# Row degrees of the second and third row groups taken partly from the transposed blocks already on chip, with an early PSUM collection and a reused sum buffer

A Trainium2 kernel in raw Bass, reviewed for correctness before it was run.

## The reference

~~~python
import numpy as np
import jax
import jax.numpy as jnp
def _softmax(x, axis=-1):
    return jax.nn.softmax(x, axis=axis)
def _gelu(x):
    return jax.nn.gelu(x, approximate=True)
def _silu(x):
    return jax.nn.silu(x)
def _sigmoid(x):
    return jax.nn.sigmoid(x)
def _layernorm(x, axis=-1, eps=1e-05):
    m = jnp.mean(x, axis=axis, keepdims=True)
    v = jnp.var(x, axis=axis, keepdims=True)
    return (x - m) / jnp.sqrt(v + eps)
def _scatter_add(tgt, idx, src, axis=0):
    return tgt.at[idx].add(src)
def _segment_sum(src, seg, n):
    return jax.ops.segment_sum(src, seg, n)
kernel_name = 'mk_adj_resnorm_d1_adj_r2_9b4b28'
def setup_inputs(seed: int=0):
    np.random.seed(seed)
    _w = jnp.asarray
    def _rec_inputs():
        import jax
        import jax.numpy as jnp
        _gk = jax.random.key(seed)
        x = -0.0005207 + 1.001 * jax.random.normal(jax.random.fold_in(_gk, 1), (4096, 128), jnp.float32)
        _a = jax.random.bernoulli(jax.random.fold_in(_gk, 2), 0.000976562, (4096, 4096))
        _a = jnp.logical_or(_a, jnp.eye(4096, dtype=bool))
        _af = _a.astype(jnp.float32)
        _af = _af * jax.random.uniform(jax.random.fold_in(_gk, 3), (4096, 4096), jnp.float32, 0.05, 1)
        adj = _af
        return (x, adj)
    x, adj = _rec_inputs()
    def _L0_gnn_setup():
        import jax, jax.numpy as jnp
        import numpy as np
        N, IN_DIM, HID = (4096, 128, 128)
        def _gcn_layer(x, adj, W, b):
            d_inv_sqrt = (jnp.sum(adj, axis=1) + 1e-09) ** (-0.5)
            msg = d_inv_sqrt[:, None] * adj * d_inv_sqrt[None, :] @ x
            return jax.nn.relu(msg @ W + b)
        key = jax.random.key(seed)
        ks = jax.random.split(key, 9)
        feature_x = jax.random.normal(ks[0], (N, IN_DIM), dtype=jnp.float32)
        spatial_x = jax.random.normal(ks[1], (N, IN_DIM), dtype=jnp.float32)
        adj = jax.random.uniform(ks[2], (N, N), dtype=jnp.float32)
        s_in = 1.0 / np.sqrt(IN_DIM)
        s_hid = 1.0 / np.sqrt(2 * HID)
        W_f = jax.random.uniform(ks[3], (IN_DIM, HID), dtype=jnp.float32, minval=-s_in, maxval=s_in)
        b_f = jax.random.uniform(ks[4], (HID,), dtype=jnp.float32, minval=-s_in, maxval=s_in)
        W_s = jax.random.uniform(ks[5], (IN_DIM, HID), dtype=jnp.float32, minval=-s_in, maxval=s_in)
        b_s = jax.random.uniform(ks[6], (HID,), dtype=jnp.float32, minval=-s_in, maxval=s_in)
        W_att = jax.random.uniform(ks[7], (2 * HID, 1), dtype=jnp.float32, minval=-s_hid, maxval=s_hid)
        b_att = jax.random.uniform(ks[8], (1,), dtype=jnp.float32, minval=-s_hid, maxval=s_hid)
        return {'feature_x': feature_x, 'spatial_x': spatial_x, 'adj': adj, 'W_f': W_f, 'b_f': b_f, 'W_s': W_s, 'b_s': b_s, 'W_att': W_att, 'b_att': b_att}
    _L0_gnn_all = _L0_gnn_setup()
    _L0_gnn_in = {k: v for k, v in _L0_gnn_all.items() if k in ('spatial_x', 'W_f', 'b_f', 'W_s', 'b_s', 'W_att', 'b_att')}
    del _L0_gnn_all
    return {'x': x, 'adj': adj, 'L0_gnn_spatial_x': _L0_gnn_in['spatial_x'], 'L0_gnn_W_f': _L0_gnn_in['W_f'], 'L0_gnn_b_f': _L0_gnn_in['b_f'], 'L0_gnn_W_s': _L0_gnn_in['W_s'], 'L0_gnn_b_s': _L0_gnn_in['b_s'], 'L0_gnn_W_att': _L0_gnn_in['W_att'], 'L0_gnn_b_att': _L0_gnn_in['b_att']}
def reference(x, adj, L0_gnn_spatial_x, L0_gnn_W_f, L0_gnn_b_f, L0_gnn_W_s, L0_gnn_b_s, L0_gnn_W_att, L0_gnn_b_att):
    import jax
    import jax.numpy as jnp
    def _L0_gnn_ref(feature_x, spatial_x, adj, W_f, b_f, W_s, b_s, W_att, b_att):
        import jax, jax.numpy as jnp
        import numpy as np
        N, IN_DIM, HID = (4096, 128, 128)
        def _gcn_layer(x, adj, W, b):
            d_inv_sqrt = (jnp.sum(adj, axis=1) + 1e-09) ** (-0.5)
            msg = d_inv_sqrt[:, None] * adj * d_inv_sqrt[None, :] @ x
            return jax.nn.relu(msg @ W + b)
        H_f = _gcn_layer(feature_x, adj, W_f, b_f)
        H_s = _gcn_layer(spatial_x, adj, W_s, b_s)
        H_cat = jnp.concatenate([H_f, H_s], axis=1)
        attn = jax.nn.sigmoid(H_cat @ W_att + b_att)
        return attn * H_f + (1.0 - attn) * H_s
    x = _layernorm(x + _L0_gnn_ref(x, L0_gnn_spatial_x, adj, L0_gnn_W_f, L0_gnn_b_f, L0_gnn_W_s, L0_gnn_b_s, L0_gnn_W_att, L0_gnn_b_att), axis=-1)
    return x
_drawn_inputs = setup_inputs
def setup_inputs(seed=0):
    import zlib
    import numpy as np
    out = dict(_drawn_inputs(seed))
    spreads = {}
    factors = {'L0_gnn_b_f': 3.271, 'L0_gnn_b_s': 2.998, 'L0_gnn_W_att': 5.685}
    for name, (base, spread) in spreads.items():
        noise = np.random.default_rng([zlib.crc32(name.encode()), seed]).standard_normal(out[name].shape)
        drawn = base * np.exp(spread * noise) if base else spread * noise
        out[name] = jnp.asarray(drawn.astype(out[name].dtype))
    for name, factor in factors.items():
        out[name] = (out[name] * factor).astype(out[name].dtype)
    return out
~~~

## The kernel before

This version passed the check below.

~~~python
from contextlib import ExitStack
import concourse.bass as bass
from concourse import mybir
ALU = mybir.AluOpType
ACT = mybir.ActivationFunctionType
AX = mybir.AxisListType
F32 = mybir.dt.float32
F32R = mybir.dt.float32r
P = 128
IB = 512
GT = 4
RAWS = 3
SPLITS = 3
NATS = 3
YRING = 8
ROWS = 12
PIECED = 2
def plan(T):
    G = T // GT
    runs, items = [], []
    def spread(gs, tiles):
        new = [len(runs) + i for i in range(len(gs))]
        runs.extend((g, tiles, i) for i, g in enumerate(gs))
        items.extend([(e, t) for e in new] for t in tiles)
    def column(gs, tiles, pairs=4):
        new = [len(runs) + i for i in range(len(gs))]
        runs.extend((g, tiles, i % pairs) for i, g in enumerate(gs))
        blocks = [(e, t) for e in new for t in tiles]
        items.extend(blocks[i:i + 4] for i in range(0, len(blocks), 4))
    low_gs, high_gs = list(range(4)), list(range(4, G))
    for tiles in ([0, 1], [2, 3]):
        spread(low_gs, tiles)
        column(high_gs, tiles)
    for s in range(1, G - 2):
        tiles = list(range(s * GT, (s + 1) * GT))
        if s < G - 3:
            spread(low_gs, tiles)
            column(high_gs, tiles)
        else:
            column(high_gs[2:] + low_gs + high_gs[:2], tiles, 3)
    first = len(runs)
    s6, s7 = list(range((G - 2) * GT, (G - 1) * GT)), list(range((G - 1) * GT, T))
    runs.extend((g, s6 + s7, g % 3) for g in range(G))
    order = [(0, s6), (1, s6), (0, s7), (1, s7)] + [(g, s) for g in range(2, G) for s in (s6, s7)]
    items.extend([(first + g, t) for t in s] for g, s in order)
    return runs, items
def build(nc, At, adj, xs_in, W_f, W_s, b_f, b_s, W_att, b_att, out):
    N = adj.shape[0]
    F = W_f.shape[0]
    H = W_f.shape[1]
    H2 = 2 * H
    T = N // P
    G = T // GT
    assert F == P and H == P and T % GT == 0 and G == 8
    runs, items = plan(T)
    K = len(items)
    FINAL = K - 2 * G
    FIRST_LAST = len(runs) - G
    BLK = GT * IB
    assert K == T * G // GT
    def sweeps(k):
        order, i = [], 0
        while i < GT:
            n = i
            while n < GT and items[k][n][0] == items[k][i][0]:
                n += 1
            order += [(j, half) for half in range(2) for j in range(i, n)]
            i = n
        return order
    done_no, last_signal, end_item = {}, {}, {}
    for k in range(K):
        for j, half in sweeps(k):
            e, t = items[k][j]
            if t == runs[e][1][-1]:
                done_no[e, half] = len(done_no) + 1
                last_signal[k] = ("half", len(done_no))
                end_item[e] = k
        j, half = sweeps(k)[-1]
        e, t = items[k][j]
        if t != runs[e][1][-1]:
            last_signal[k] = ("early", 1 + sum(s == "early" for s, n in last_signal.values()))
    evac_order = sorted(range(len(runs)), key=lambda e: done_no[e, 0])
    evac_no = {e: i for i, e in enumerate(evac_order)}
    ends = [end_item[FIRST_LAST + g] for g in range(G)]
    def same_pair_before(e):
        return max((evac_no[d] for d in range(e) if runs[d][2] == runs[e][2]), default=None)
    def same_group_before(e):
        return max((evac_no[d] for d in range(e) if runs[d][0] == runs[e][0]), default=None)
    BY_COLUMN = [G - 2, G - 1]
    FULL = (G - 2) * GT
    OWN_COLUMNS = 2 * G
    parts = {k: [] for k in range(K)}
    for k, r in [(0, 0), (1, 1), (5, 3), (8, 4), (9, 5), (10, 6), (11, 7)]:
        parts[k] = [2 * r, 2 * r + 1]
    parts[3], parts[4] = [4], [5]
    for n, k in zip(range(16, 24), [13, 14, 15, 16, 16, 17, 17, 18]):
        parts[k].append(n)
    for n in range(24, 36):
        parts[n - 5].append(n)
    for n in range(36, 2 * FULL):
        parts[31 + (n - 36) * 8 // 11].append(n)
    for i in range(2 * GT):
        parts[FINAL - 8 + i * 6 // 8].append(2 * FULL + i)
    def tile_of(n):
        return n // 2 if n < 2 * FULL else FULL + n - 2 * FULL
    def last_part(r):
        return 2 * r + 1 if r < FULL else 2 * FULL + r - FULL
    def summed_blocks(k):
        return [j for j, (e, t) in enumerate(items[k])
                if OWN_COLUMNS <= k < FINAL and runs[e][0] in BY_COLUMN]
    def blocks_summed(k):
        return sum(len(summed_blocks(i)) for i in range(k + 1))
    SHARED = [0, 1, 3]
    X_AFTER = {6: 1, 12: 2, 20: 3, 28: 4, 36: 5, 39: 6, 43: 7}
    EVACUATE_FIRST = [k for k in range(K) if k < 2 * G or k in (17, 25, 33)]
    COLLECT = FINAL - 6
    def y_position(r):
        whole = next(k for k in range(K) if last_part(r) in parts[k])
        s = r // GT
        if s < 2:
            return whole
        free = (s - 1) * G + 2
        return max(whole, free) if r < FULL else max(whole, free, COLLECT + 4)
    y_at = {k: [] for k in range(K)}
    for r in range(T):
        y_at[y_position(r)].append(r)
    H_F, H_S, H_ALL = slice(0, H), slice(H, H2), slice(0, H2)
    DIF = slice(H2, H2 + F)
    L_MIX, L_JOIN, L_SQUARE, L_NORM = 4, 5, 6, 7
    TAIL = G - 1
    PAIRS = [range(u, u + 2) for u in range((G - 1) * GT, T, 2)]
    def group_at(k, lag):
        return next((g for g in range(G) if FINAL + (ends[g] - FINAL) + lag == k), None)
    At_v = At.rearrange("(k p c) -> k p c", p=P, c=BLK)
    adj_v = adj.rearrange("(r p) (h c) -> r h p c", p=P, h=2)
    adj_ends = adj.rearrange("(r p) (q c) -> r p q c", p=P, q=4)[:, :, 0::3, :]
    xs_v = xs_in.rearrange("(m p t f) -> m p t f", p=P, t=GT, f=H2)
    out_v = out.rearrange("(r p) f -> r p f", p=P)
    bf_v = b_f.rearrange("(a h) -> a h", a=1).to_broadcast([P, H])
    bs_v = b_s.rearrange("(a h) -> a h", a=1).to_broadcast([P, H])
    watt_v = W_att.rearrange("h a -> a h").to_broadcast([P, H2])
    batt_v = b_att.rearrange("(a h) -> a h", a=1).to_broadcast([P, 1])
    with ExitStack() as ctx:
        def sb(name, shape, dt=F32):
            return ctx.enter_context(nc.sbuf_tensor(name, shape, dt))
        def ps(name, shape, dt=F32):
            return ctx.enter_context(nc.psum_tensor(name, shape, dt))
        def sem(name):
            return ctx.enter_context(nc.semaphore(name))
        raw = sb("raw", [P, RAWS, BLK])
        nat = sb("nat", [P, NATS, N // 2])
        Ah = sb("Ah", [P, SPLITS, BLK], F32R)
        Al = sb("Al", [P, SPLITS, BLK], F32R)
        acc = sb("acc", [P, G, 2, IB])
        Yh = sb("Yh", [P, YRING, H2], F32R)
        Yl = sb("Yl", [P, YRING, H2], F32R)
        xs = sb("xs", [P, T, H2])
        rs = sb("rs", [P, T, 2])
        rs0 = sb("rs0", [P, 2, 5])
        S = sb("S", [P, len(BY_COLUMN), IB])
        ones = sb("ones", [P, 1])
        dg = sb("dg", [P, T])
        D = sb("D", [P, T])
        mhalf = sb("mhalf", [P, GT])
        epsc = sb("epsc", [P, GT])
        Wfs = sb("Wfs", [P, H2])
        bias = sb("bias", [P, H2])
        watt = sb("watt", [P, H2])
        batt = sb("batt", [P, 1])
        fin = sb("fin", [P, ROWS, H2 + F])
        lg = sb("lg", [P, T])
        att = sb("att", [P, T])
        st6 = sb("st6", [P, 6])
        mv = sb("mv", [P, T, 2])
        vare = sb("vare", [P, T])
        rstd = sb("rstd", [P, T])
        shift = sb("shift", [P, T])
        less = sb("less", [P, T])
        ysum = sb("ysum", [P, T])
        ysq = sb("ysq", [P, T])
        dsum = sb("dsum", [P, T - FULL])
        share = sb("share", [P, GT])
        zero = sb("zero", [P, GT])
        tiny = sb("tiny", [P, GT])
        sums = ps("sums", [P, 4, 2, IB])
        raw_in = [sem(f"raw_in{i}") for i in range(RAWS)]
        raw1_in = [sem(f"raw1_in{i}") for i in range(GT)]
        nat_in = [sem(f"nat_in{i}") for i in range(NATS)]
        x_first = sem("x_first")
        xs_sem = [sem(f"xs_in{i}") for i in range(G)]
        const_in = sem("const_in")
        pool_const = sem("pool_const")
        rs_act = sem("rs_act")
        rs_dve = sem("rs_dve")
        part_ok = sem("part_ok")
        block_sum_ok = sem("block_sum_ok")
        collected = sem("collected")
        column_ok = sem("column_ok")
        dg_ok = sem("dg_ok")
        D_ok = sem("D_ok")
        Yh_ok = sem("Yh_ok")
        Yl_ok = sem("Yl_ok")
        high_ok = sem("high_ok")
        low_ok = sem("low_ok")
        early_done = sem("early_done")
        half_done = sem("half_done")
        evac_ok = sem("evac_ok")
        w_ok = sem("w_ok")
        z_ok = sem("z_ok")
        relu_ok = sem("relu_ok")
        dif_ok = sem("dif_ok")
        res_ok = sem("res_ok")
        logit_ok = sem("logit_ok")
        ysq_ok = sem("ysq_ok")
        dsum_ok = sem("dsum_ok")
        gate_ok = sem("gate_ok")
        y_ok = sem("y_ok")
        stats_ok = sem("stats_ok")
        aggr_ok = sem("aggr_ok")
        vare_ok = sem("vare_ok")
        rstd_ok = sem("rstd_ok")
        less_ok = sem("less_ok")
        shift_ok = sem("shift_ok")
        norm_ok = sem("norm_ok")
        stored = sem("stored")
        block = ctx.enter_context(nc.Block())
        def item_done(eng, k):
            which, n = last_signal[k]
            eng.wait_ge(half_done if which == "half" else early_done, n)
        def raw_here(eng, k, piece):
            if k == 1:
                eng.wait_ge(raw1_in[piece], 16)
            else:
                slot = k % RAWS
                eng.wait_ge(raw_in[slot], 16 * (k // RAWS + (0 if slot == 1 else 1)))
        def pieces(k):
            return [(i, i + 1) for i in range(GT)] if k < PIECED else [(0, GT)]
        def nat_here(eng, n):
            eng.wait_ge(nat_in[n % NATS], 16 * (n // NATS + 1))
        def part_summed(eng, n):
            eng.wait_ge(rs_act, n + 1)
            if n in SHARED:
                eng.wait_ge(rs_dve, SHARED.index(n) + 1)
        @block.sync
        def _(sp):
            def load_item(k):
                if k >= RAWS:
                    sp.wait_ge(low_ok, GT * (k - RAWS + 1))
                    if summed_blocks(k - RAWS):
                        sp.wait_ge(block_sum_ok, blocks_summed(k - RAWS))
                if k == 1:
                    for i in range(GT):
                        sp.dma_start(raw[:, k, i * IB:(i + 1) * IB],
                                     At_v[k, :, i * IB:(i + 1) * IB]).then_inc(raw1_in[i], 16)
                else:
                    sp.dma_start(raw[:, k % RAWS, :], At_v[k]).then_inc(raw_in[k % RAWS], 16)
            def load_part(n):
                r = tile_of(n)
                if n >= NATS:
                    part_summed(sp, n - NATS)
                if r < FULL:
                    sp.dma_start(nat[:, n % NATS, :], adj_v[r, n % 2]).then_inc(nat_in[n % NATS], 16)
                else:
                    sp.dma_start(nat[:, n % NATS, :].rearrange("p (q c) -> p q c", q=2),
                                 adj_ends[r]).then_inc(nat_in[n % NATS], 16)
            def load_x(m):
                sp.dma_start(xs[:, m * GT:(m + 1) * GT, :], xs_v[m]).then_inc(xs_sem[m], 16)
            sp.dma_start(xs[:, 0:1, :], xs_v[0, :, 0:1, :]).then_inc(x_first, 16)
            for k in range(K):
                for n in parts[k]:
                    load_part(n)
                if k == 1:
                    sp.dma_start(xs[:, 1:GT, :], xs_v[0, :, 1:GT, :]).then_inc(xs_sem[0], 16)
                load_item(k)
                if k in X_AFTER:
                    load_x(X_AFTER[k])
                if k == 3 * G:
                    sp.dma_start(Wfs[:, 0:H], W_f).then_inc(const_in, 16)
                    sp.dma_start(Wfs[:, H:H2], W_s).then_inc(const_in, 16)
                    sp.dma_start(bias[:, 0:H], bf_v).then_inc(const_in, 16)
                    sp.dma_start(bias[:, H:H2], bs_v).then_inc(const_in, 16)
                    sp.dma_start(watt[:, :], watt_v).then_inc(const_in, 16)
                    sp.dma_start(batt[:, :], batt_v).then_inc(const_in, 16)
            for r in range(T):
                sp.wait_ge(norm_ok, r + 1)
                sp.dma_start(out_v[r], xs[:, r, 0:F]).then_inc(stored, 16)
            sp.wait_ge(stored, 16 * T)
        @block.tensor
        def _(pe):
            def block_of(k, j, half):
                e, t = items[k][j]
                g, tiles, pair = runs[e]
                first, last = t == tiles[0], t == tiles[-1]
                to = sums[:, pair, half, :]
                hs = slice(half * H, (half + 1) * H)
                cols = slice(j * IB, (j + 1) * IB)
                high, low = Ah[:, k % SPLITS, cols], Al[:, k % SPLITS, cols]
                pe.matmul(to, Yh[:, t % YRING, hs], high, start=first, stop=False)
                pe.matmul(to, Yl[:, t % YRING, hs], high, start=False, stop=False)
                mm = pe.matmul(to, Yh[:, t % YRING, hs], low, start=False, stop=last)
                if last:
                    mm.then_inc(half_done, 1)
                return mm
            def weigh(g):
                pe.wait_ge(evac_ok, 2 * (evac_no[FIRST_LAST + g] + 1))
                if g >= 1:
                    pe.wait_ge(z_ok, GT * g)
                for q in range(GT):
                    for half in range(2):
                        mm = pe.matmul(sums[:, 3, q // 2, (q % 2) * H2 + half * H:(q % 2) * H2 + (half + 1) * H],
                                       acc[:, g, half, q * P:(q + 1) * P],
                                       Wfs[:, half * H:(half + 1) * H], start=True, stop=True)
                    mm.then_inc(w_ok, 1)
            def collect():
                pe.wait_ge(block_sum_ok, blocks_summed(FINAL))
                pe.wait_ge(evac_ok, 2 * (max(evac_no[e] for e in range(FIRST_LAST) if runs[e][2] == 3) + 1))
                for i in range(len(BY_COLUMN)):
                    for q in range(GT):
                        c = i * GT + q
                        mm = pe.matmul(sums[:, 3, 0, c:c + 1], S[:, i, q * P:(q + 1) * P], ones[:, :],
                                       start=True, stop=True)
                mm.then_inc(collected, 1)
            started = set()
            for k in range(K):
                pe.wait_ge(Yl_ok, max(t for e, t in items[k]) + 1)
                if k == FINAL:
                    pe.wait_ge(const_in, 16 * 6)
                if k >= PIECED:
                    pe.wait_ge(low_ok, GT * (k + 1))
                due = group_at(k, 1)
                for step, (j, half) in enumerate(sweeps(k)):
                    if step == GT and due == TAIL - 1:
                        weigh(due)
                    if k < PIECED and half == 0:
                        pe.wait_ge(low_ok, GT * k + j + 1)
                    e = items[k][j][0]
                    if e not in started:
                        started.add(e)
                        if same_pair_before(e) is not None:
                            pe.wait_ge(evac_ok, 2 * (same_pair_before(e) + 1))
                    mm = block_of(k, j, half)
                if last_signal[k][0] == "early":
                    mm.then_inc(early_done, 1)
                if due is not None and due < TAIL - 1:
                    weigh(due)
                if k == COLLECT:
                    collect()
            weigh(TAIL)
        @block.vector
        def _(dve):
            def low(k):
                if k >= SPLITS:
                    item_done(dve, k - SPLITS)
                for a, b in pieces(k):
                    raw_here(dve, k, a)
                    dve.wait_ge(high_ok, GT * k + b)
                    dve.tensor_tensor(Al[:, k % SPLITS, a * IB:b * IB], raw[:, k % RAWS, a * IB:b * IB],
                                      Ah[:, k % SPLITS, a * IB:b * IB],
                                      ALU.subtract).then_inc(low_ok, b - a)
                    if k < PIECED and a == 0:
                        y_low(k)
            def y_low(r):
                dve.wait_ge(Yh_ok, r + 1)
                dve.wait_ge(D_ok, r + 1)
                if r >= YRING:
                    item_done(dve, 8 * (r // GT - 1) - 1)
                dve.scalar_tensor_tensor(out=Yl[:, r % YRING, :], in0=xs[:, r, :], scalar=D[:, r:r + 1],
                                         in1=Yh[:, r % YRING, :].bitcast(F32), op0=ALU.mult,
                                         op1=ALU.subtract).then_inc(Yl_ok, 1)
            def evacuate(e):
                g, tiles, pair = runs[e]
                for half in range(2):
                    dve.wait_ge(half_done, done_no[e, half])
                    if same_group_before(e) is None:
                        dve.tensor_copy(acc[:, g, half, :], sums[:, pair, half, :]).then_inc(evac_ok, 1)
                    else:
                        dve.wait_ge(evac_ok, 2 * same_group_before(e) + half + 1)
                        dve.tensor_tensor(acc[:, g, half, :], sums[:, pair, half, :], acc[:, g, half, :],
                                          ALU.add).then_inc(evac_ok, 1)
            def affine(r):
                q = r % GT
                dve.wait_ge(w_ok, 2 * (r // 2 + 1))
                if r == 0:
                    dve.wait_ge(const_in, 16 * 6)
                if r >= ROWS:
                    dve.wait_ge(y_ok, r - ROWS + 1)
                dve.scalar_tensor_tensor(out=fin[:, r % ROWS, H_ALL],
                                         in0=sums[:, 3, q // 2, (q % 2) * H2:(q % 2 + 1) * H2],
                                         scalar=D[:, r:r + 1], in1=bias[:, :], op0=ALU.mult,
                                         op1=ALU.add).then_inc(z_ok, 1)
            def logit(r):
                dve.wait_ge(relu_ok, r + 1)
                dve.wait_ge(dif_ok, r + 1)
                dve.wait_ge(res_ok, r + 1)
                dve.scalar_tensor_tensor(out=fin[:, r % ROWS, H_ALL], in0=fin[:, r % ROWS, H_ALL], scalar=0.0,
                                         in1=watt[:, :], op0=ALU.add, op1=ALU.mult,
                                         accum_out=lg[:, r:r + 1]).then_inc(logit_ok, 1)
            def join(r):
                dve.wait_ge(gate_ok, r + 1)
                dve.wait_ge(dif_ok, r + 1)
                dve.wait_ge(res_ok, r + 1)
                dve.scalar_tensor_tensor(out=xs[:, r, 0:F], in0=fin[:, r % ROWS, DIF], scalar=att[:, r:r + 1],
                                         in1=xs[:, r, 0:F], op0=ALU.mult, op1=ALU.add,
                                         accum_out=ysum[:, r:r + 1]).then_inc(y_ok, 1)
            def statistics(r):
                dve.wait_ge(y_ok, r + 1)
                if r > T - GT:
                    dve.wait_ge(aggr_ok, r - (T - GT))
                dve.bn_stats(st6[:, :], xs[:, r, 0:F]).then_inc(stats_ok, 1)
                dve.wait_ge(stats_ok, r - (T - GT) + 1)
                dve.bn_aggr(mv[:, r, :], st6[:, :]).then_inc(aggr_ok, 1)
            def of_group(g):
                return range(g * GT, (g + 1) * GT)
            def own_share(n):
                nat_here(dve, n)
                dve.tensor_reduce(rs0[:, 1, n:n + 1], nat[:, n % NATS, N // 4:N // 2], AX.X,
                                  ALU.add).then_inc(rs_dve, 1)
            own_share(0)
            own_share(1)
            evacuated = set()
            def evacuate_new(runs_ended):
                for e in runs_ended:
                    if e not in evacuated:
                        evacuated.add(e)
                        evacuate(e)
            for k in range(K):
                ended = [e for e in evac_order if end_item[e] == k - 2]
                evacuate_new(ended if k in EVACUATE_FIRST else ended[:1] if len(ended) == GT else [])
                if k == 1:
                    own_share(3)
                g = group_at(k, L_JOIN)
                if g is not None:
                    for r in of_group(g):
                        logit(r)
                low(k)
                for r in y_at[k]:
                    if r >= PIECED:
                        y_low(r)
                if g is not None:
                    for r in of_group(g):
                        join(r)
                g = group_at(k, L_MIX)
                if g is not None:
                    for r in of_group(g):
                        affine(r)
                evacuate_new(ended)
            for r in of_group(TAIL - 2):
                logit(r)
            for r in of_group(TAIL - 2):
                join(r)
            for r in of_group(TAIL - 1):
                affine(r)
            for r in of_group(TAIL - 1):
                logit(r)
            for r in of_group(TAIL - 1):
                join(r)
            evacuate(evac_order[-1])
            for r in of_group(TAIL):
                affine(r)
            for rows in PAIRS:
                for r in rows:
                    logit(r)
            for rows in PAIRS:
                for r in rows:
                    join(r)
                for r in rows:
                    statistics(r)
        @block.scalar
        def _(act):
            def high(k):
                if k >= SPLITS:
                    item_done(act, k - SPLITS)
                for a, b in pieces(k):
                    raw_here(act, k, a)
                    act.activation(Ah[:, k % SPLITS, a * IB:b * IB], raw[:, k % RAWS, a * IB:b * IB],
                                   ACT.Copy).then_inc(high_ok, b - a)
                    if k < PIECED and a == 0:
                        y_high(k)
            def row_sum(n):
                r = tile_of(n)
                nat_here(act, n)
                if n in SHARED:
                    act.activation(nat[:, n % NATS, 0:N // 4], nat[:, n % NATS, 0:N // 4], ACT.Copy,
                                   accum_out=rs0[:, 0, n:n + 1]).then_inc(rs_act, 1)
                else:
                    h = n % 2 if r < FULL else 0
                    act.activation(nat[:, n % NATS, :], nat[:, n % NATS, :], ACT.Copy,
                                   accum_out=rs[:, r, h:h + 1]).then_inc(rs_act, 1)
            def column_sums():
                act.wait_ge(collected, 1)
                act.activation(rs[:, FULL:T, 1], sums[:, 3, 0, 0:T - FULL], ACT.Copy).then_inc(column_ok, 1)
            def y_high(r):
                act.wait_ge(D_ok, r + 1)
                if r == 0:
                    act.wait_ge(x_first, 16)
                else:
                    act.wait_ge(xs_sem[r // GT], 16)
                if r >= YRING:
                    item_done(act, 8 * (r // GT - 1) - 1)
                act.activation(Yh[:, r % YRING, :], xs[:, r, :], ACT.Copy,
                               scale=D[:, r:r + 1]).then_inc(Yh_ok, 1)
            def relu(r):
                act.wait_ge(z_ok, r + 1)
                act.activation(fin[:, r % ROWS, H_ALL], fin[:, r % ROWS, H_ALL], ACT.Relu).then_inc(relu_ok, 1)
            def gate(rows):
                a, b = rows[0], rows[-1] + 1
                act.wait_ge(logit_ok, b)
                act.activation(att[:, a:b], lg[:, a:b], ACT.Sigmoid, bias=batt[:, :]).then_inc(gate_ok, b - a)
            def square(r):
                act.wait_ge(less_ok, r + 1)
                act.activation(fin[:, r % ROWS, H_F], xs[:, r, 0:F], ACT.Square, bias=less[:, r:r + 1],
                               accum_out=ysq[:, r:r + 1]).then_inc(ysq_ok, 1)
            def normalise(r):
                act.wait_ge(shift_ok, r + 1)
                act.activation(xs[:, r, 0:F], xs[:, r, 0:F], ACT.Identity,
                               bias=shift[:, r:r + 1], scale=rstd[:, r:r + 1]).then_inc(norm_ok, 1)
            def of_group(g):
                return range(g * GT, (g + 1) * GT)
            for k in range(K):
                for n in parts[k]:
                    row_sum(n)
                high(k)
                if k == COLLECT + 3:
                    column_sums()
                for r in y_at[k]:
                    if r >= PIECED:
                        y_high(r)
                if k == FINAL:
                    act.wait_ge(const_in, 16 * 6)
                g = group_at(k, L_JOIN)
                if g is not None:
                    gate(of_group(g))
                g = group_at(k, L_NORM)
                if g is not None:
                    for r in of_group(g):
                        normalise(r)
                g = group_at(k, L_SQUARE)
                if g is not None:
                    for r in of_group(g):
                        square(r)
                g = group_at(k, L_MIX)
                if g is not None:
                    for r in of_group(g):
                        relu(r)
            for r in of_group(TAIL - 3):
                normalise(r)
            gate(of_group(TAIL - 2))
            for r in of_group(TAIL - 1):
                relu(r)
            for r in of_group(TAIL - 2):
                square(r)
            gate(of_group(TAIL - 1))
            for r in of_group(TAIL - 2):
                normalise(r)
            for r in of_group(TAIL - 1):
                square(r)
            for r in of_group(TAIL):
                relu(r)
            for rows in PAIRS:
                gate(rows)
            for r in of_group(TAIL - 1):
                normalise(r)
            for r in of_group(TAIL):
                normalise(r)
        @block.gpsimd
        def _(pool):
            def degree(r):
                part_summed(pool, last_part(r))
                pool.tensor_scalar(dg[:, r:r + 1], rs[:, r, 0:1], rs[:, r, 1:2], 1e-9,
                                   ALU.add, ALU.add).then_inc(dg_ok, 1)
                pool.wait_ge(dg_ok, r + 1)
                pool.tensor_tensor(D[:, r:r + 1], dg[:, r:r + 1], mhalf[:, 0:1], ALU.pow).then_inc(D_ok, 1)
            def shared_degree(r):
                part_summed(pool, 2 * r)
                first = (rs0[:, 0, 0:1], rs0[:, 1, 0:1]) if r == 0 else (rs[:, 1, 0:1], zero[:, 0:1])
                pool.tensor_scalar(rs0[:, r, 4:5], first[0], first[1], 1e-9,
                                   ALU.add, ALU.add).then_inc(part_ok, 1)
                part_summed(pool, 2 * r + 1)
                pool.wait_ge(part_ok, r + 1)
                n = 2 * r + 1
                pool.tensor_scalar(dg[:, r:r + 1], rs0[:, 0, n:n + 1], rs0[:, 1, n:n + 1], rs0[:, r, 4:5],
                                   ALU.add, ALU.add).then_inc(dg_ok, 1)
                pool.wait_ge(dg_ok, r + 1)
                pool.tensor_tensor(D[:, r:r + 1], dg[:, r:r + 1], mhalf[:, 0:1], ALU.pow).then_inc(D_ok, 1)
            def last_degrees(rows):
                a, b = rows[0], rows[-1] + 1
                part_summed(pool, last_part(b - 1))
                pool.wait_ge(column_ok, 1)
                pool.tensor_tensor(dsum[:, a - FULL:b - FULL], rs[:, a:b, 0], rs[:, a:b, 1],
                                   ALU.add).then_inc(dsum_ok, b - a)
                pool.wait_ge(dsum_ok, b - FULL)
                pool.tensor_tensor(dg[:, a:b], dsum[:, a - FULL:b - FULL], tiny[:, 0:b - a],
                                   ALU.add).then_inc(dg_ok, b - a)
                pool.wait_ge(dg_ok, b)
                pool.tensor_tensor(D[:, a:b], dg[:, a:b], mhalf[:, 0:b - a], ALU.pow).then_inc(D_ok, b - a)
            def sum_block(k, j):
                g = runs[items[k][j][0]][0] - BY_COLUMN[0]
                n = blocks_summed(k - 1) + summed_blocks(k).index(j)
                raw_here(pool, k, j)
                if n >= 1:
                    pool.wait_ge(block_sum_ok, n)
                pool.tensor_tensor(S[:, g, :], S[:, g, :], raw[:, k % RAWS, j * IB:(j + 1) * IB],
                                   ALU.add).then_inc(block_sum_ok, 1)
            def mix(r):
                f = fin[:, r % ROWS, :]
                pool.wait_ge(relu_ok, r + 1)
                pool.tensor_tensor(f[:, DIF], f[:, H_F], f[:, H_S], ALU.subtract).then_inc(dif_ok, 1)
                pool.tensor_tensor(xs[:, r, 0:F], xs[:, r, 0:F], f[:, H_S], ALU.add).then_inc(res_ok, 1)
            def mean(rows):
                a, b = rows[0], rows[-1] + 1
                if a < T - GT:
                    pool.wait_ge(y_ok, b)
                    pool.tensor_tensor(less[:, a:b], ysum[:, a:b], share[:, 0:b - a], ALU.mult).then_inc(less_ok, b - a)
                else:
                    pool.wait_ge(aggr_ok, b - (T - GT))
                    pool.tensor_tensor(less[:, a:b], zero[:, 0:b - a], mv[:, a:b, 0],
                                       ALU.subtract).then_inc(less_ok, b - a)
            def deviation(rows):
                a, b = rows[0], rows[-1] + 1
                if a < T - GT:
                    pool.wait_ge(ysq_ok, b)
                    pool.tensor_scalar(vare[:, a:b], ysq[:, a:b], 1.0 / F, 1e-5, ALU.mult,
                                       ALU.add).then_inc(vare_ok, b - a)
                else:
                    pool.tensor_tensor(vare[:, a:b], mv[:, a:b, 1], epsc[:, 0:b - a], ALU.add).then_inc(vare_ok, b - a)
                pool.wait_ge(vare_ok, b)
                pool.tensor_tensor(rstd[:, a:b], vare[:, a:b], mhalf[:, 0:b - a], ALU.pow).then_inc(rstd_ok, b - a)
                pool.wait_ge(rstd_ok, b)
                pool.wait_ge(less_ok, b)
                pool.tensor_tensor(shift[:, a:b], less[:, a:b], rstd[:, a:b], ALU.mult).then_inc(shift_ok, b - a)
            pool.memset(mhalf[:, :], -0.5).then_inc(pool_const, 1)
            pool.memset(epsc[:, :], 1e-5).then_inc(pool_const, 1)
            pool.memset(zero[:, :], 0.0).then_inc(pool_const, 1)
            pool.memset(S[:, :, :], 0.0).then_inc(pool_const, 1)
            pool.memset(ones[:, :], 1.0).then_inc(pool_const, 1)
            pool.memset(tiny[:, :], 1e-9).then_inc(pool_const, 1)
            pool.memset(share[:, :], -1.0 / F).then_inc(pool_const, 1)
            pool.wait_ge(pool_const, 7)
            shared_degree(0)
            shared_degree(1)
            for k in range(2, FINAL):
                for r in range(2, FULL):
                    if last_part(r) in parts[k]:
                        degree(r)
                for j in summed_blocks(k):
                    sum_block(k, j)
            last_degrees(range(FULL, FULL + GT))
            last_degrees(range(FULL + GT, T))
            pool.wait_ge(const_in, 16 * 6)
            def of_group(g):
                return range(g * GT, (g + 1) * GT)
            for g in range(G):
                if g >= 1:
                    mean(of_group(g - 1))
                if g == TAIL:
                    deviation(of_group(g - 1))
                for r in of_group(g):
                    mix(r)
                if 1 <= g < TAIL:
                    deviation(of_group(g - 1))
            for rows in PAIRS:
                mean(rows)
                deviation(rows)
def kernel(**inputs):
    import numpy as np
    import concourse.bacc as bacc
    from concourse.bass_utils import run_bass_kernel_spmd
    nc = bacc.Bacc("TRN2", target_bir_lowering=False, num_devices=1)
    adj = np.ascontiguousarray(inputs["adj"])
    T = adj.shape[0] // P
    runs, items = plan(T)
    At = np.empty((len(items), P, GT, IB), adj.dtype)
    for k, blocks in enumerate(items):
        for j, (e, t) in enumerate(blocks):
            g = runs[e][0]
            At[k, :, j, :] = adj[g * IB:(g + 1) * IB, t * P:(t + 1) * P].T
    both = np.concatenate([inputs["x"], inputs["L0_gnn_spatial_x"]], axis=1)
    both = both.reshape(T // GT, GT, P, -1).transpose(0, 2, 1, 3)
    arrays = {"in_At": At.reshape(-1), "in_adj": adj, "in_xs": np.ascontiguousarray(both).reshape(-1)}
    for name in ["W_f", "W_s", "b_f", "b_s", "W_att", "b_att"]:
        arrays[f"in_{name}"] = np.ascontiguousarray(inputs[f"L0_gnn_{name}"])
    args = [nc.dram_tensor(name, a.shape, F32, kind="ExternalInput").ap() for name, a in arrays.items()]
    args.append(nc.dram_tensor("out", inputs["x"].shape, F32, kind="ExternalOutput").ap())
    build(nc, *args)
    return run_bass_kernel_spmd(nc, [arrays], core_ids=[0]).results[0]["out"]
~~~

## The change

The rows of groups 1 and 2 no longer load their full adjacency rows a second time to obtain degrees. The columns already streamed as transposed blocks are summed on GpSimd into the two planes of `S`, reduced over partitions by a ones matmul into a free PSUM bank, and moved to `early` by VectorE. Only the remaining columns are loaded in natural layout and summed on ScalarE. The planes of `S` serve groups 1 and 2 first and groups 6 and 7 later, so the first block of each use is a copy and the memset of `S` goes away.

~~~diff
--- before.py
+++ after.py
@@ -88,8 +88,10 @@
         return max((evac_no[d] for d in range(e) if runs[d][0] == runs[e][0]), default=None)
     BY_COLUMN = [G - 2, G - 1]
     FULL = (G - 2) * GT
     OWN_COLUMNS = 2 * G
+    EARLY_SUMS = {1: 6, 2: 13}
+    PLANE = {1: 0, 2: 1, G - 2: 0, G - 1: 1}
     parts = {k: [] for k in range(K)}
     for k, r in [(0, 0), (1, 1), (5, 3), (8, 4), (9, 5), (10, 6), (11, 7)]:
         parts[k] = [2 * r, 2 * r + 1]
     parts[3], parts[4] = [4], [5]
@@ -106,11 +108,21 @@
     def last_part(r):
         return 2 * r + 1 if r < FULL else 2 * FULL + r - FULL
     def summed_blocks(k):
         return [j for j, (e, t) in enumerate(items[k])
-                if OWN_COLUMNS <= k < FINAL and runs[e][0] in BY_COLUMN]
+                if (OWN_COLUMNS <= k < FINAL and runs[e][0] in BY_COLUMN)
+                or (runs[e][0] in EARLY_SUMS and t < runs[e][0] * GT)]
     def blocks_summed(k):
         return sum(len(summed_blocks(i)) for i in range(k + 1))
+    def first_of_plane(k, j):
+        g = runs[items[k][j][0]][0]
+        return (k, j) == next((i, b) for i in range(K) for b in summed_blocks(i) if runs[items[i][b][0]][0] == g)
+    def last_summed(g):
+        return max(i for i in range(FINAL) for b in summed_blocks(i) if runs[items[i][b][0]][0] == g)
+    def own_columns(n):
+        g = tile_of(n) // GT
+        width = (N - g * IB) // 2
+        return g * IB + n % 2 * width, g * IB + (n % 2 + 1) * width
     SHARED = [0, 1, 3]
     X_AFTER = {6: 1, 12: 2, 20: 3, 28: 4, 36: 5, 39: 6, 43: 7}
     EVACUATE_FIRST = [k for k in range(K) if k < 2 * G or k in (17, 25, 33)]
     COLLECT = FINAL - 6
@@ -178,8 +190,9 @@
         less = sb("less", [P, T])
         ysum = sb("ysum", [P, T])
         ysq = sb("ysq", [P, T])
         dsum = sb("dsum", [P, T - FULL])
+        early = sb("early", [P, 3 * GT])
         share = sb("share", [P, GT])
         zero = sb("zero", [P, GT])
         tiny = sb("tiny", [P, GT])
         sums = ps("sums", [P, 4, 2, IB])
@@ -195,8 +208,10 @@
         part_ok = sem("part_ok")
         block_sum_ok = sem("block_sum_ok")
         collected = sem("collected")
         column_ok = sem("column_ok")
+        early_collected = sem("early_collected")
+        early_ok = sem("early_ok")
         dg_ok = sem("dg_ok")
         D_ok = sem("D_ok")
         Yh_ok = sem("Yh_ok")
         Yl_ok = sem("Yl_ok")
@@ -257,9 +272,13 @@
             def load_part(n):
                 r = tile_of(n)
                 if n >= NATS:
                     part_summed(sp, n - NATS)
-                if r < FULL:
+                if r // GT in EARLY_SUMS:
+                    a, b = own_columns(n)
+                    sp.dma_start(nat[:, n % NATS, 0:b - a],
+                                 adj[r * P:(r + 1) * P, a:b]).then_inc(nat_in[n % NATS], 16)
+                elif r < FULL:
                     sp.dma_start(nat[:, n % NATS, :], adj_v[r, n % 2]).then_inc(nat_in[n % NATS], 16)
                 else:
                     sp.dma_start(nat[:, n % NATS, :].rearrange("p (q c) -> p q c", q=2),
                                  adj_ends[r]).then_inc(nat_in[n % NATS], 16)
@@ -319,8 +338,16 @@
                         c = i * GT + q
                         mm = pe.matmul(sums[:, 3, 0, c:c + 1], S[:, i, q * P:(q + 1) * P], ones[:, :],
                                        start=True, stop=True)
                 mm.then_inc(collected, 1)
+            def collect_early(g, k):
+                pe.wait_ge(block_sum_ok, blocks_summed(last_summed(g)))
+                pe.wait_ge(evac_ok, 2 * (max(evac_no[e] for e in range(len(runs))
+                                             if runs[e][2] == 3 and end_item[e] <= k) + 1))
+                for q in range(GT):
+                    mm = pe.matmul(sums[:, 3, 0, q:q + 1], S[:, PLANE[g], q * P:(q + 1) * P], ones[:, :],
+                                   start=True, stop=True)
+                mm.then_inc(early_collected, 1)
             started = set()
             for k in range(K):
                 pe.wait_ge(Yl_ok, max(t for e, t in items[k]) + 1)
                 if k == FINAL:
@@ -337,13 +364,19 @@
                     if e not in started:
                         started.add(e)
                         if same_pair_before(e) is not None:
                             pe.wait_ge(evac_ok, 2 * (same_pair_before(e) + 1))
+                        taken = [g for g in EARLY_SUMS if EARLY_SUMS[g] < k]
+                        if runs[e][2] == 3 and taken:
+                            pe.wait_ge(early_ok, taken[-1])
                     mm = block_of(k, j, half)
                 if last_signal[k][0] == "early":
                     mm.then_inc(early_done, 1)
                 if due is not None and due < TAIL - 1:
                     weigh(due)
+                for g in EARLY_SUMS:
+                    if k == EARLY_SUMS[g]:
+                        collect_early(g, k)
                 if k == COLLECT:
                     collect()
             weigh(TAIL)
         @block.vector
@@ -410,12 +443,17 @@
                 dve.wait_ge(stats_ok, r - (T - GT) + 1)
                 dve.bn_aggr(mv[:, r, :], st6[:, :]).then_inc(aggr_ok, 1)
             def of_group(g):
                 return range(g * GT, (g + 1) * GT)
+            def early_sums(g):
+                dve.wait_ge(early_collected, g)
+                dve.tensor_tensor(early[:, g * GT:(g + 1) * GT], sums[:, 3, 0, 0:GT], tiny[:, :],
+                                  ALU.add).then_inc(early_ok, 1)
             def own_share(n):
                 nat_here(dve, n)
                 dve.tensor_reduce(rs0[:, 1, n:n + 1], nat[:, n % NATS, N // 4:N // 2], AX.X,
                                   ALU.add).then_inc(rs_dve, 1)
+            dve.wait_ge(pool_const, 6)
             own_share(0)
             own_share(1)
             evacuated = set()
             def evacuate_new(runs_ended):
@@ -427,8 +465,11 @@
                 ended = [e for e in evac_order if end_item[e] == k - 2]
                 evacuate_new(ended if k in EVACUATE_FIRST else ended[:1] if len(ended) == GT else [])
                 if k == 1:
                     own_share(3)
+                for g in EARLY_SUMS:
+                    if k == EARLY_SUMS[g] + 2:
+                        early_sums(g)
                 g = group_at(k, L_JOIN)
                 if g is not None:
                     for r in of_group(g):
                         logit(r)
@@ -483,9 +524,10 @@
                     act.activation(nat[:, n % NATS, 0:N // 4], nat[:, n % NATS, 0:N // 4], ACT.Copy,
                                    accum_out=rs0[:, 0, n:n + 1]).then_inc(rs_act, 1)
                 else:
                     h = n % 2 if r < FULL else 0
-                    act.activation(nat[:, n % NATS, :], nat[:, n % NATS, :], ACT.Copy,
+                    a, b = own_columns(n) if r // GT in EARLY_SUMS else (0, N // 2)
+                    act.activation(nat[:, n % NATS, 0:b - a], nat[:, n % NATS, 0:b - a], ACT.Copy,
                                    accum_out=rs[:, r, h:h + 1]).then_inc(rs_act, 1)
             def column_sums():
                 act.wait_ge(collected, 1)
                 act.activation(rs[:, FULL:T, 1], sums[:, 3, 0, 0:T - FULL], ACT.Copy).then_inc(column_ok, 1)
@@ -564,10 +606,13 @@
                 normalise(r)
         @block.gpsimd
         def _(pool):
             def degree(r):
+                if r // GT in EARLY_SUMS:
+                    pool.wait_ge(early_ok, r // GT)
                 part_summed(pool, last_part(r))
-                pool.tensor_scalar(dg[:, r:r + 1], rs[:, r, 0:1], rs[:, r, 1:2], 1e-9,
+                third = early[:, r:r + 1] if r // GT in EARLY_SUMS else 1e-9
+                pool.tensor_scalar(dg[:, r:r + 1], rs[:, r, 0:1], rs[:, r, 1:2], third,
                                    ALU.add, ALU.add).then_inc(dg_ok, 1)
                 pool.wait_ge(dg_ok, r + 1)
                 pool.tensor_tensor(D[:, r:r + 1], dg[:, r:r + 1], mhalf[:, 0:1], ALU.pow).then_inc(D_ok, 1)
             def shared_degree(r):
@@ -593,15 +638,19 @@
                                    ALU.add).then_inc(dg_ok, b - a)
                 pool.wait_ge(dg_ok, b)
                 pool.tensor_tensor(D[:, a:b], dg[:, a:b], mhalf[:, 0:b - a], ALU.pow).then_inc(D_ok, b - a)
             def sum_block(k, j):
-                g = runs[items[k][j][0]][0] - BY_COLUMN[0]
+                g = runs[items[k][j][0]][0]
                 n = blocks_summed(k - 1) + summed_blocks(k).index(j)
                 raw_here(pool, k, j)
-                if n >= 1:
+                if first_of_plane(k, j):
+                    if g in BY_COLUMN:
+                        pool.wait_ge(early_collected, PLANE[g] + 1)
+                    pool.tensor_copy(S[:, PLANE[g], :], raw[:, k % RAWS, j * IB:(j + 1) * IB]).then_inc(block_sum_ok, 1)
+                else:
                     pool.wait_ge(block_sum_ok, n)
-                pool.tensor_tensor(S[:, g, :], S[:, g, :], raw[:, k % RAWS, j * IB:(j + 1) * IB],
-                                   ALU.add).then_inc(block_sum_ok, 1)
+                    pool.tensor_tensor(S[:, PLANE[g], :], S[:, PLANE[g], :], raw[:, k % RAWS, j * IB:(j + 1) * IB],
+                                       ALU.add).then_inc(block_sum_ok, 1)
             def mix(r):
                 f = fin[:, r % ROWS, :]
                 pool.wait_ge(relu_ok, r + 1)
                 pool.tensor_tensor(f[:, DIF], f[:, H_F], f[:, H_S], ALU.subtract).then_inc(dif_ok, 1)
@@ -630,15 +679,16 @@
                 pool.tensor_tensor(shift[:, a:b], less[:, a:b], rstd[:, a:b], ALU.mult).then_inc(shift_ok, b - a)
             pool.memset(mhalf[:, :], -0.5).then_inc(pool_const, 1)
             pool.memset(epsc[:, :], 1e-5).then_inc(pool_const, 1)
             pool.memset(zero[:, :], 0.0).then_inc(pool_const, 1)
-            pool.memset(S[:, :, :], 0.0).then_inc(pool_const, 1)
             pool.memset(ones[:, :], 1.0).then_inc(pool_const, 1)
             pool.memset(tiny[:, :], 1e-9).then_inc(pool_const, 1)
             pool.memset(share[:, :], -1.0 / F).then_inc(pool_const, 1)
-            pool.wait_ge(pool_const, 7)
-            shared_degree(0)
-            shared_degree(1)
+            pool.wait_ge(pool_const, 6)
+            for r in range(PIECED):
+                shared_degree(r)
+                for j in summed_blocks(r):
+                    sum_block(r, j)
             for k in range(2, FINAL):
                 for r in range(2, FULL):
                     if last_part(r) in parts[k]:
                         degree(r)
~~~

## The check

The check is the build for the chip, then a run in the instruction-level simulator with its race detector on. The run must end, and the outputs must be finite and agree with the reference within bounds. The ways it can end:

A. it passes
B. a data race: two accesses to the same memory (SBUF, PSUM or DRAM) that nothing orders, a PSUM bank conflict among them
C. a semaphore race: a wait that different increments can meet, or an increment or clear that is not ordered with a wait and can change what the wait sees
D. deadlock or hang: instructions wait on each other for ever, whether the build finds the cycle, the simulator stops, or the run times out
E. NaN or inf turns up in an output or on the way
F. wrong values: finite, but they differ from the reference by more than the check allows
G. a read of memory that was never written or still holds another tile's data, or an access out of bounds
H. the build refuses the kernel: no space, an operand or instruction that the hardware rules do not allow, or a check of the builder such as low-precision accumulation
I. the chip stops the program with an error

## The review, before the run

Sizes: T=32, G=8, K=64, FINAL=48. Items 0, 1, 4, 5 and 8–11 carry tiles 0–7 of groups 0–3. Items 2, 3, 6, 7 and 12–15 carry groups 4–7.

**Block sums and `raw`.** `summed_blocks` gives two blocks at items 0, 1, 4 and 5, one block (group 2) at items 8–11, then groups 6 and 7 from item 22. The cumulative counts are 2, 4, 6, 8, 9, 10, 11, 12, and finally 44. `load_item` waits for `blocks_summed(k - RAWS)` before it overwrites a slot, so GpSimd's reads are covered. `raw_here` for item 1 uses `raw1_in[j]`. Safe.

**`S` planes.** The first use of each plane is a `tensor_copy`, so removing the memset leaves no unwritten read. Reuse at items 22 and 23 waits for `early_collected` 1 and 2, signalled by the last ones matmul. PE reads after `block_sum_ok` 8 and 12. Safe.

**PSUM pair 3.** `collect_early(1, 6)` waits for `evac_ok` 24, which covers run 11, the last pair-3 run ended by item 6. The next pair-3 user is run 15 in item 7, and it waits for `early_ok` 1. `collect_early(2, 13)` waits for `evac_ok` 40 (run 19). Run 23 in item 15 waits for `early_ok` 2. No bank is shared at one time.

**Constants and widths.** Six memsets match `wait_ge(pool_const, 6)` on both engines, and `tiny` is ready before VectorE uses it. `own_columns` gives halves of 1792 and 1536 columns starting at `g * IB`, which complement t < 4 and t < 8. ScalarE reads only the loaded range. The 1e-9 enters once, through `tiny`. SBUF grows by 48 bytes per partition, to about 207.8 kB, which fits.

**Order of waits for group 1.** `degree(4)` runs at k=8, because part 9 is in `parts[8]`. VectorE runs `early_sums(1)` at k = 6 + 2 = 8, ahead of `low(8)` and `y_low(4)`. PE has finished item 6 and its collection by then without needing item 8. It closes with no slack.

**Order of waits for group 2.** This is the place that deserves the least trust.
- The unchanged list `zip(range(16, 24), [13, 14, 15, 16, 16, 17, 17, 18])` puts part 17, the last part of row tile 8, in `parts[14]`.
- `y_position(8)` is max(14, (2−1)·8+2 = 10) = 14, so `y_at[14]` is [8].
- At k=14 VectorE runs `low(14)` and then `y_low(8)`, which waits for `Yh_ok` 9 and `D_ok` 9.
- `Yh_ok` 9 comes from `y_high(8)` on ScalarE, which itself waits for `D_ok` 9.
- `D_ok` gets one increment per tile here, so the ninth is the one from `degree(8)`. That function now begins with `pool.wait_ge(early_ok, r // GT)`, a wait for 2.
- The second `early_ok` increment comes only from `early_sums(2)`, issued by VectorE under `k == EARLY_SUMS[g] + 2`, that is k = 15.

VectorE's stream is in order, so k=15 cannot start before `y_low(8)` passes at k=14. VectorE waits on GpSimd (directly and through ScalarE), and GpSimd waits on an instruction later in VectorE's own stream. No other increment of `early_ok` or `D_ok` breaks the cycle. PE can finish item 14 but stops at item 15, which needs `low(15)`; SP then starves too.

Nothing before that point looks racy or refused: same-engine increments of `block_sum_ok` and `evac_ok` are counted in program order, as in the passing version.

Chances: A 3, B 2, C 1, D 91, E 0, F 1, G 1, H 1, I 0.
Forecast: D

## The result

The version deadlocked.

~~~text
DeadlockException: Deadlock detected!
simulate(): machine quiescent with 5 timeline(s) still parked — deadlock:
  core 0 I-141: parked on SemWait { wait: SyncWait { sync_type: semaphore, id: 121, ant_name: Some("rs_act"), wait_mode: sem_ge_imm, wait_value: Some(19), wait_reg: None }, receive_overhead_ns: 0 }
  core 0 I-2453: parked on SemWait { wait: SyncWait { sync_type: semaphore, id: 131, ant_name: Some("Yh_ok"), wait_mode: sem_ge_imm, wait_value: Some(9), wait_reg: None }, receive_overhead_ns: 11 }
  core 0 I-3481: parked on SemWait { wait: SyncWait { sync_type: semaphore, id: 130, ant_name: Some("D_ok"), wait_mode: sem_ge_imm, wait_value: Some(9), wait_reg: None }, receive_overhead_ns: 4 }
  core 0 I-4092: parked on SemWait { wait: SyncWait { sync_type: semaphore, id: 128, ant_name: Some("early_ok"), wait_mode: sem_ge_imm, wait_value: Some(2), wait_reg: None }, receive_overhead_ns: 8 }
  core 0 I-822: parked on SemWait { wait: SyncWait { sync_type: semaphore, id: 134, ant_name: Some("low_ok"), wait_mode: sem_ge_imm, wait_value: Some(64), wait_reg: None }, receive_overhead_ns: 12 }
  Core 0: ACT waits for PL, PL waits for DVE, DVE waits for ACT.
  Core 0: ACT is stuck at I-3481 (EventSemaphore, just before kernel.py:542): D_ok (Sem130) is 8 and must be >= 9. PL I-4095 (TensorTensor, kernel.py:617) would add 1, but comes 2 instructions after I-4092, where PL is stuck; 17 more instructions would add to it.
  Core 0: PL is stuck at I-4092 (EventSemaphore, just before kernel.py:614): early_ok (Sem128) is 1 and must be >= 2. DVE I-2462 (TensorTensor, kernel.py:449) would add 1, but comes 6 instructions after I-2453, where DVE is stuck.
  Core 0: DVE is stuck at I-2453 (EventSemaphore, just before kernel.py:400): Yh_ok (Sem131) is 8 and must be >= 9. ACT I-3482 (Activation, kernel.py:542) would add 1, but comes 1 instruction after I-3481, where ACT is stuck; 23 more instructions would add to it.
  Core 0: SP is stuck at I-141 (DMACopy, kernel.py:278): rs_act (Sem121) is 18 and must be >= 19. ACT I-3484 (Activation, kernel.py:529) would add 1, but comes 2 instructions after I-3481, where ACT is stuck; 37 more instructions would add to it.
  Core 0: PE is stuck at I-822 (EventSemaphore, just before kernel.py:317): low_ok (Sem134) is 60 and must be >= 64. DVE I-2466 (TensorTensor, kernel.py:390) would add 4, but comes 9 instructions after I-2453, where DVE is stuck; 48 more instructions would add to it.
~~~

## The repair

A later version passed the same check. Against the failing version:

~~~diff
--- before.py
+++ after.py
@@ -89,7 +89,7 @@
     BY_COLUMN = [G - 2, G - 1]
     FULL = (G - 2) * GT
     OWN_COLUMNS = 2 * G
-    EARLY_SUMS = {1: 6, 2: 13}
+    EARLY_SUMS = {1: 6, 2: 12}
     PLANE = {1: 0, 2: 1, G - 2: 0, G - 1: 1}
     parts = {k: [] for k in range(K)}
     for k, r in [(0, 0), (1, 1), (5, 3), (8, 4), (9, 5), (10, 6), (11, 7)]:
@@ -132,6 +132,8 @@
         if s < 2:
             return whole
         free = (s - 1) * G + 2
+        if s in EARLY_SUMS:
+            return max(whole, free, EARLY_SUMS[s] + 2)
         return max(whole, free) if r < FULL else max(whole, free, COLLECT + 4)
     y_at = {k: [] for k in range(K)}
     for r in range(T):
~~~

## Which parts matter

Each of these was run through the same check:

- only the part of the repair at lines 92 to 92 (from `EARLY_SUMS = {1: 6, 2: 13}`) of the failing version: passed the check
- only the part of the repair at lines 135 to 135 (from `return max(whole, free) if r < FULL else max(whole, free, COLLECT + 4)`) of the failing version: passed the check

## Why

**Cause.** The change gives `degree(r)` a new condition for groups 1 and 2, `pool.wait_ge(early_ok, r // GT)`. VectorE fulfils it under `if k == EARLY_SUMS[g] + 2:`. With `EARLY_SUMS = {1: 6, 2: 13}`, `early_sums(2)` stands in trip 15 of VectorE's item loop. `y_position` was not told of this condition, and it places the first tile of group 2 one trip earlier.

**The arithmetic.** Tile 8 is `r = 8`, so `s` is 2, `free` is (2 − 1)·8 + 2 = 10, and `last_part(8)` is 17. The list beginning `zip(range(16, 24), [13, 14, ...` puts part 17 in `parts[14]`. So `whole` is 14, and `y_position(8)` is max(14, 10) = 14.

**Code order.**
- VectorE: `low(14)`, then `y_low(8)` in trip 14, then `early_sums(2)` near the head of trip 15, after that trip's first evacuations and before `low(15)`. The tool agrees: I-2462, which would raise `early_ok`, comes after I-2453, where VectorE is stuck.
- ScalarE: `y_high(8)` in trip 14. Its wait for `D_ok` comes before the activation that raises `Yh_ok`.
- GpSimd: `degree(8)`, where the wait for `early_ok` comes before the operation that raises `D_ok`.

**Who waits for whom.** `D_ok` stands at 8, one increment for each of tiles 0 to 7.
1. VectorE needs `Yh_ok` 9 from ScalarE's `y_high(8)`.
2. ScalarE needs `D_ok` 9 from `degree(8)`.
3. GpSimd needs `early_ok` 2 from `early_sums(2)`, which is behind VectorE's own stuck wait.

The report states this ring: "ACT waits for PL, PL waits for DVE, DVE waits for ACT."

The other two engines are victims.
- PE needs `low_ok` 64 = 4·(15 + 1), that is item 15. The value 60 means items 0 to 14 are split. PE is past `collect_early(2, 13)`, so the matmuls that `early_sums(2)` reads had already been issued.
- SP needs `rs_act` 19. That is the load of part 21, waiting for the sum of part 18, which ScalarE takes up in trip 15.

Group 1 has the same structure but closes. `early_sums(1)` is in trip 8 and tile 4 is placed in trip 8, and the `early_sums` call stands before the `y_low` calls within a trip.

**The repair.** Each part passed the check alone, so either one is enough.
- `EARLY_SUMS = {1: 6, 2: 12}` moves `early_sums(2)` to trip 14, ahead of `y_low(8)`. Group 2's last early block is in item 11, so nothing is missing from the sum after item 12. The wait on `evac_ok` stays at 40, because run 19 is the last run on pair 3 to end by item 12 or by item 13.
- `return max(whole, free, EARLY_SUMS[s] + 2)`, with 13 kept, moves tile 8 to trip 15, behind `early_sums(2)`. Tile 8 is first multiplied in item 16, so this is early enough.

Both cure the fault: they put the producer before the consumer in VectorE's stream, and no wait is dropped. With both applied, the new `return` changes no position. Tile 8 is max(14, 10, 14) = 14, and tiles 9 to 11 already stand at 16, 17 and 18. There it serves as a guard for group 2 against later changes to the schedule; group 1 returns earlier, under `if s < 2:`, and is not covered by it.

**Not settled.** The runs shown give no timings, so they do not say which of the two repairs is faster.

## On a chip

The fault should hang a chip too. It rests on the code's own semaphore waits, and the Trainium skill's page on debugging hangs lists an unsatisfiable set of semaphore waits as a cause of a kernel that never returns. A run on a chip is not run.

## The review in hindsight

The forecast was right and named the ring that the tool reports. The deciding step was to evaluate `y_position(8)` with numbers, max(14, 10) = 14, and to set it against `k == EARLY_SUMS[g] + 2`, that is 15. The review then noted that "VectorE's stream is in order, so k=15 cannot start before `y_low(8)` passes at k=14."

Doing the same count for group 1 first was useful. It came out at 8 against 8, "with no slack", which showed that one trip more would be fatal.

The predictions for the bystanders held as well. PE stopped at item 15 (`low_ok` 60 of 64) and SP starved. The wait values of 9 for `Yh_ok` and `D_ok` and 2 for `early_ok` are the ones printed.

One detail is looser than the run. The review has VectorE waiting on GpSimd "directly and through ScalarE". In `y_low` the wait for `Yh_ok` comes first, so VectorE stops there and never reaches its own wait for `D_ok`. The ring is the same either way.

## What to carry to other kernels

When a change gives a value a new prerequisite made by another engine, recompute the trip in which each consumer of that value stands. The rule that placed the consumers may still know only the old prerequisites. If the engine that makes the prerequisite also consumes the result, compare the two places in that one in-order stream: the producer must come first, in an earlier trip or earlier within the same trip. Do this count for every group, since here group 1 closed with equal trips and group 2 missed by one.
